# A change to a kernel

A Trainium2 kernel in Tile for eight cores. Each change is traced through the code before it is run; then its result is given, and at the end why.

## The inputs

From the reference program:

~~~python
kernel_name = 'mk_perceiver_d1_seqx_r2_023283'
~~~

The reference program's inputs, by name, type and shape, before any split over the cores:

~~~text
x: bfloat16 [64, 32, 512]
ctx_768: bfloat16 [64, 257, 384]
L0_xattn_Wq: bfloat16 [512, 1024]
L0_xattn_Wk: bfloat16 [384, 1024]
L0_xattn_Wv: bfloat16 [384, 1024]
L0_xattn_Wo: bfloat16 [1024, 512]
L0_xattn_bo: bfloat16 [512]
L0_attn_Wq: bfloat16 [512, 1024]
L0_attn_Wk: bfloat16 [512, 1024]
L0_attn_Wv: bfloat16 [512, 1024]
L0_attn_Wo: bfloat16 [1024, 512]
L0_attn_rel_bias_emb: bfloat16 [32, 16]
L0_ffn_clip_x: bfloat16 [1]
L0_ffn_clip_down: bfloat16 [1]
L0_ffn_w_gate: bfloat16 [1408, 512]
L0_ffn_w_up: bfloat16 [1408, 512]
L0_ffn_w_down: bfloat16 [512, 1408]
~~~

## The kernel

This version passes the check below.

~~~python
import contextlib
import math
import ml_dtypes
import numpy as np
import concourse.tile as tile
from concourse import mybir
from concourse.replica_groups import get_cc_xor_peer_info
BF = mybir.dt.bfloat16
F32 = mybir.dt.float32
AF = mybir.ActivationFunctionType
OP = mybir.AluOpType
AX = mybir.AxisListType
GROUPS = [list(range(8))]
MAGIC = 12582912.0
OFF = 1536.0
F16 = mybir.dt.float16
def input_shard_spec():
    a = ("core_a", "core_b", "hbm")
    return {
        "x": (a, None, None),
        "ctx_768": (a, None, None),
        "L0_ffn_w_gate": (a, None),
        "L0_ffn_w_up": (a, None),
        "L0_ffn_w_down": (a, None),
    }
def _bucket(rp):
    nb = 16
    out = nb if rp > 0 else 0
    n = abs(rp)
    max_exact = nb // 2
    if n < max_exact:
        return out + n
    v = max_exact + int(
        np.float32(np.log(np.float32(n) / np.float32(max_exact)))
        / np.float32(math.log(128 / max_exact))
        * np.float32(nb - max_exact)
    )
    return out + min(v, nb - 1)
def _consts():
    ident = np.eye(128, dtype=np.float32)
    p = np.arange(128)
    bsel = (p[:, None] % 32 == np.arange(32)[None, :]).astype(np.float32)
    m4 = (p[:, None] // 32 == np.arange(4)[None, :]).astype(np.float32)
    mb = (p[:, None] % 4 == np.arange(4)[None, :]).astype(np.float32)
    m16 = ((p[:, None] // 4) % 16 == np.arange(16)[None, :]).astype(np.float32)
    oh = np.zeros((128, 64), np.float32)
    for m in range(63):
        oh[_bucket(31 - m), m] = 1.0
    rep = np.zeros((128, 128), np.float32)
    rep[0:32] = (np.arange(32)[:, None] == np.arange(128)[None, :] % 32)
    return np.concatenate([ident, bsel, m4, mb, m16, oh, rep], axis=1)
def kernel(tc: tile.TileContext, ins: dict, outs: list) -> None:
    nc = tc.nc
    out = outs[0]
    V, S, T, G = nc.vector, nc.scalar, nc.tensor, nc.gpsimd
    cn = _consts()
    cd = nc.inline_tensor(cn.astype(ml_dtypes.bfloat16), name="cpack")
    cf = nc.inline_tensor(np.eye(128, dtype=np.float32), name="cident")
    NCN = cn.shape[1]
    pools = []
    def enter(p):
        v = p.__enter__()
        pools.append(p)
        return v
    W = enter(tc.sbuf_pool(name="w", bufs=1))
    K = enter(tc.sbuf_pool(name="k", bufs=2))
    D = enter(tc.tile_pool(name="d", bufs=1, space=tile.bass.MemoryType.DRAM))
    PP = enter(tc.psum_pool(name="pp", bufs=1))
    BANKS = {"s": 3, "t": 1, "u": 2, "b": 2}
    streams = {"pre": "ub", "w": "ssst", "mid": "b", "A": "b", "A2": "bbt", "B": "susus", "F": "susbsubt"}
    turn = dict.fromkeys(streams, 0)
    def pa(shape, dt=F32, name="pa", st="mid", tag=None):
        if tag is None:
            tag = streams[st][turn[st] % len(streams[st])]
            turn[st] += 1
        return PP.tile(shape, dt, tag=tag, name=name, bufs=BANKS[tag])
    pid = nc.sync.partition_id()
    wz = W.tile([128, 512], BF, name="wz", tag="wz")
    G.memset(wz[:], 0.0)
    def warm(n, w=512, tag=None):
        p = pa([128, 512], name="pwarm", st="pre", tag=tag)
        for _ in range(n):
            T.matmul(out=p[:, 0:w], lhsT=wz[:, 0:128], rhs=wz[:, 0:w], start=True, stop=True)
    S.preload_act_table_set("exp_and_others")
    warm(13)
    early = W.tile([128, 12288], BF, name="early", tag="early")
    wq = early[:, 0:4096].rearrange("p (k c) -> p k c", k=4)
    wk = early[:, 4096:7168].rearrange("p (k c) -> p k c", k=3)
    wkT = early[:, 7168:10240].rearrange("p (j d) -> p j d", j=8)
    qT = early[:, 10240:12288].rearrange("p (j t) -> p j t", j=8)
    x_sb = W.tile([128, 2, 512], BF, name="x_sb")
    nc.sync.dma_start(out=x_sb[:], in_=ins["x"].rearrange("(n b) s d -> (b s) n d", n=2))
    cst = W.tile([128, NCN], BF, name="cst")
    nc.scalar.dma_start(out=cst[:], in_=cd[:, :])
    ident = cst[:, 0:128]
    bsel = cst[:, 128:160]
    m4 = cst[:, 160:164]
    mb = cst[:, 164:168]
    m16 = cst[:, 168:184]
    ohr = cst[:, 184:248]
    rep = cst[:, 248:376]
    def wsrc(key):
        return ins[key].rearrange("(k p) c -> p k c", p=128)
    def wload(key, kchunks, cols, name, tag=None):
        t = W.tile([128, kchunks, cols], BF, name=name, tag=tag or name)
        nc.sync.dma_start(out=t[:], in_=wsrc(key))
        return t
    for i in range(2):
        nc.sync.dma_start(out=wq[:, 2 * i:2 * i + 2, :], in_=wsrc("L0_xattn_Wq")[:, 2 * i:2 * i + 2, :])
    for i in range(3):
        nc.sync.dma_start(out=wk[:, i:i + 1, :], in_=wsrc("L0_xattn_Wk")[:, i:i + 1, :])
    ctx = ins["ctx_768"]
    ctxn = W.tile([128, 8, 2, 384], BF, name="ctxn", tag="ctxn")
    ctxl = W.tile([8, 384], BF, name="ctxl")
    nc.scalar.dma_start(out=ctxl[:], in_=ctx[:, 256, :])
    def ctx_load(b):
        nc.sync.dma_start(out=ctxn[:, b:b + 2], in_=ctx[b:b + 2, 0:256, :].rearrange("b (p k) d -> p b k d", k=2))
    ctx_load(0)
    raw = W.tile([128, 2048], BF, name="raw", tag="raw")
    wr = raw[0:88, :].rearrange("p (n h) -> p n h", n=4)
    wg_r = wr[:, 0:2, :]
    wu_r = wr[:, 2:4, :]
    nc.sync.dma_start(out=wg_r, in_=ins["L0_ffn_w_gate"].rearrange("(n p) h -> p n h", p=88))
    nc.sync.dma_start(out=wu_r, in_=ins["L0_ffn_w_up"].rearrange("(n p) h -> p n h", p=88))
    for b in range(2, 8, 2):
        ctx_load(b)
    wv = wload("L0_xattn_Wv", 3, 1024, "wv")
    wo = wload("L0_xattn_Wo", 8, 512, "wo", tag="wo")
    bo = W.tile([128, 512], BF, name="bo")
    nc.scalar.dma_start(out=bo[:], in_=ins["L0_xattn_bo"][:].partition_broadcast(128))
    identf = W.tile([128, 128], F32, name="identf")
    nc.scalar.dma_start(out=identf[:], in_=cf[:, :])
    clips = W.tile([128, 2], BF, name="clips")
    nc.scalar.dma_start(out=clips[:, 0:1], in_=ins["L0_ffn_clip_x"][:].partition_broadcast(128))
    nc.scalar.dma_start(out=clips[:, 1:2], in_=ins["L0_ffn_clip_down"][:].partition_broadcast(128))
    emb = W.tile([32, 16], BF, name="emb")
    nc.scalar.dma_start(out=emb[:], in_=ins["L0_attn_rel_bias_emb"][:, :])
    aq = wload("L0_attn_Wq", 4, 1024, "aq")
    ak = wload("L0_attn_Wk", 4, 1024, "ak")
    av = wload("L0_attn_Wv", 4, 1024, "av")
    ao = wload("L0_attn_Wo", 8, 512, "ao")
    wd_r = W.tile([64, 1, 1408], BF, name="wd_r", tag="x3")
    nc.sync.dma_start(out=wd_r[:, 0, :], in_=ins["L0_ffn_w_down"][:, :])
    nhalf = W.tile([128, 2], F32, name="nhalf")
    G.memset(nhalf[:], -0.5)
    offs = W.tile([128, 1], F32, name="offs")
    G.memset(offs[:], OFF)
    plm = []
    for tt in range(2):
        t = W.tile([128, 4, 32], BF, name=f"plm{tt}")
        G.memset(t[:], 0.0)
        plm.append(t)
    def ln_stats(xt, nm):
        st = K.tile([128, 6], F32, name="st" + nm, bufs=1)
        mv = K.tile([128, 2], F32, name="mv" + nm, bufs=1)
        ve = K.tile([128, 1], F32, name="ve" + nm, bufs=1)
        rs = K.tile([128, 1], F32, name="rs" + nm, bufs=1)
        V.bn_stats(out=st[:], in_=xt)
        V.bn_aggr(out=mv[:], in_=st[:])
        V.tensor_scalar_add(ve[:], mv[:, 1:2], 1e-5)
        G.tensor_tensor(out=rs[:], in0=ve[:], in1=nhalf[:, 0:1], op=OP.pow)
        return mv[:, 0:1], rs[:]
    def cp(eng, dst, src):
        if eng is S:
            S.copy(out=dst, in_=src)
        else:
            V.tensor_copy(dst, src)
    def transpose_to(dst, src, eng, st, n=4):
        p = pa([128, n, 128], BF, name="ptr", st=st)
        for k in range(n):
            T.transpose(out=p[:, k, :], in_=src[:, k * 128:(k + 1) * 128], identity=ident)
        cp(eng, dst, p[:])
    xnT = W.tile([128, 4, 256], BF, name="xnT", tag="xnT")
    for tt in range(2):
        mu, rs = ln_stats(x_sb[:, tt, :], f"a{tt}")
        xn = K.tile([128, 512], BF, name="xn", tag=f"xn{tt}", bufs=1)
        V.tensor_scalar(out=xn[:], in0=x_sb[:, tt, :], scalar1=mu, scalar2=rs, op0=OP.subtract, op1=OP.mult)
        transpose_to(xnT[:, :, tt * 128:(tt + 1) * 128], xn, (V, S)[tt], "pre")
    xs = {}
    def make_q(half, jq, st):
        ts = slice(half * 128, half * 128 + 128)
        p = pa([128, 4, 128], name="pq", st=st)
        for jj in range(4):
            j = jq * 4 + jj
            for k in range(4):
                xs["q"] = T.matmul(out=p[:, jj, :], lhsT=wq[:, k, j * 128:(j + 1) * 128], rhs=xnT[:, k, ts], start=(k == 0), stop=(k == 3))
        if jq:
            S.mul(out=qT[:, jq * 4:jq * 4 + 4, ts], in_=p[:], mul=0.125)
        else:
            V.tensor_scalar_mul(qT[:, jq * 4:jq * 4 + 4, ts], p[:], 0.125)
    make_q(0, 0, "pre")
    make_q(0, 1, "pre")
    for j2 in range(4):
        p = pa([128, 2, 384], BF, name="pwk", st="w")
        for jj in range(2):
            j = j2 * 2 + jj
            for c in range(3):
                with tc.issue_after(xs["q"].ins):
                    T.transpose(out=p[:, jj, c * 128:(c + 1) * 128], in_=wk[:, c, j * 128:(j + 1) * 128], identity=ident)
        cp(S if j2 % 2 else V, wkT[:, 2 * j2:2 * j2 + 2, :], p[:])
    gT = W.tile([128, 3, 8, 16, 32], BF, name="gT", tag="gT")
    def make_g(qt, cs, st):
        for c in cs:
            pp = [pa([128, 8, 2, 32], name=f"pg{par}", st=st) for par in range(2)]
            last = None
            for j in range(8):
                for par in (1, 0):
                    r = slice(par * 64, par * 64 + 64)
                    with tc.issue_after(last.ins) if last else contextlib.nullcontext():
                        mm = T.matmul(out=pp[par][:, j].rearrange("p b s -> p (b s)"), lhsT=wkT[r, j, c * 128:(c + 1) * 128], rhs=qT[r, j, qt * 64:qt * 64 + 64], start=True, stop=True)
                    if j == 0:
                        last = mm
            for par in range(2):
                dst = gT[:, c, 2 * qt:2 * qt + 2].rearrange("p b (j q) s -> p q j b s", q=2)[:, par]
                cp(S if par or c == 1 else V, dst, pp[par][:])
    ctxT = W.tile([128, 8, 3, 257], BF, name="ctxT", tag="ctxT")
    ctxlR = W.tile([128, 3, 2, 16, 4], BF, name="ctxlR")
    def ctx_last():
        pl = pa([128, 3, 8], BF, name="pctl", tag="t")
        for c in range(3):
            T.transpose(out=pl[:, c, :], in_=ctxl[:, c * 128:(c + 1) * 128], identity=ident[0:8, 0:8])
        V.tensor_copy(ctxT[:, :, :, 256].rearrange("p b c -> p c b"), pl[:])
        ctxlT = W.tile([128, 3, 8], BF, name="ctxlT")
        V.tensor_copy(ctxlT[:], pl[:])
        for c in range(3):
            G.tensor_copy(ctxlR[:, c], ctxlT[:, c].rearrange("p (t b) -> p t b", t=2).unsqueeze(2).to_broadcast((128, 2, 16, 4)))
    def ctx_t(b):
        p = pa([128, 3, 256], BF, name="pct", tag="t" if b < 1 else "b")
        for c in range(3):
            for k in range(2):
                T.transpose(out=p[:, c, k * 128:(k + 1) * 128], in_=ctxn[:, b, k, c * 128:(c + 1) * 128], identity=ident)
        cp(S if b % 2 else V, ctxT[:, b, :, 0:256], p[:])
    plast = [W.tile([128, 4, 4], BF, name=f"plast{tt}") for tt in range(2)]
    def x_scores(u):
        b, g = divmod(u, 4)
        ps = pa([128, 512], name="ps", tag="s")
        for c in range(3):
            T.matmul(out=ps[:, 0:257], lhsT=gT[:, c, b, 4 * g:4 * g + 4, :].rearrange("p h s -> p (h s)"), rhs=ctxT[:, b, c, :], start=(c == 0), stop=(c == 2))
        nm = K.tile([128, 1], F32, name="nm", tag="nm", bufs=4)
        xs["mx"] = V.tensor_reduce(out=nm[:], in_=ps[:, 0:257], axis=AX.X, op=OP.max, negate=True)
        sm = K.tile([128, 1], F32, name="sm", tag="sm", bufs=4)
        P = K.tile([128, 258], BF, name="P", tag="P", bufs=6)
        xs["exp"] = S.activation(out=P[:, 0:257], in_=ps[:, 0:257], func=AF.Exp, bias=nm[:], accum_out=sm[:])
        xs[u] = (P, sm)
    def x_norm(u):
        b, g = divmod(u, 4)
        P, sm = xs[u]
        ri = K.tile([128, 1], F32, name="ri", tag="ri", bufs=4)
        V.reciprocal(ri[:], sm[:])
        G.tensor_scalar(out=P[:, 0:257], in0=P[:, 0:257], scalar1=ri[:], scalar2=1.0, op0=OP.mult, op1=OP.mult)
        xs["norm"] = G.tensor_copy(plast[b // 4][:, g:g + 1, b % 4], P[:, 256:257])
    def x_trans(u):
        b, g = divmod(u, 4)
        P = xs.pop(u)[0]
        if g == 0:
            xs["pt"] = pa([128, 2, 512], BF, name="ppt", tag="t")
        pt = xs["pt"]
        for k in range(2):
            T.transpose(out=pt[:, k, g * 128:(g + 1) * 128], in_=P[:, k * 128:(k + 1) * 128], identity=ident)
        if g == 3:
            ptS = K.tile([128, 2, 512], BF, name="ptS", tag="ptS")
            xs["cp"] = V.tensor_copy(ptS[:], pt[:])
            xs["ptS", b] = ptS
    def x_pv(b, c):
        ptS = xs["ptS", b]
        pu = pa([128, 512], name="pu", tag="u")
        for k in range(2):
            T.matmul(out=pu[:], lhsT=ctxn[:, b, k, c * 128:(c + 1) * 128], rhs=ptS[:, k, :], start=(k == 0), stop=(k == 1))
        cp(V if c == 1 else S, gT[:, c, b], pu[:].rearrange("p (h s) -> p h s", h=16))
    qq = W.tile([128, 2048], BF, name="qq", tag="qq")
    qg = qq[0:88, 0:1024].rearrange("p (n h) -> p n h", n=2)
    qu = qq[0:88, 1024:2048].rearrange("p (n h) -> p n h", n=2)
    scl = {}
    def wquant_steps(src, q, np_, n, f, nm, parts):
        mp = W.tile([np_, n, parts], F32, name="mp" + nm)
        sc = W.tile([np_, n], F32, name="sc" + nm)
        iv = W.tile([np_, n], F32, name="iv" + nm)
        scl[nm] = sc
        w = f // parts
        def peak(i, k):
            V.tensor_reduce(out=mp[:, i, k:k + 1], in_=src[:, i, k * w:(k + 1) * w], axis=AX.X, op=OP.max, apply_absolute_value=True)
        def scales():
            V.tensor_reduce(out=sc[:], in_=mp[:], axis=AX.X, op=OP.max)
            V.tensor_scalar_mul(sc[:], sc[:], 1.0 / 127.0)
            V.reciprocal(iv[:], sc[:])
        def piece(i, f0, fw):
            qf = K.tile([128, 256], F32, name="qf", tag="qf", bufs=3)
            G.tensor_scalar(out=qf[0:np_, 0:fw], in0=src[:, i, f0:f0 + fw], scalar1=iv[:, i:i + 1], scalar2=MAGIC, op0=OP.mult, op1=OP.add)
            G.tensor_scalar(out=q[:, i, f0:f0 + fw], in0=qf[0:np_, 0:fw], scalar1=-MAGIC, scalar2=1.0, op0=OP.add, op1=OP.mult)
        steps = [("mx", lambda i=i, k=k: peak(i, k)) for i in range(n) for k in range(parts)]
        steps.append(("mx", scales))
        steps += [("norm", lambda i=i, f0=f0: piece(i, f0, min(256, f - f0))) for i in range(n) for f0 in range(0, f, 256)]
        return steps
    def pinned(key, f):
        with tc.issue_after(xs[key].ins):
            f()
    mine_gu = W.tile([128, 2, 4, 176], BF, name="mine_gu")
    mine_d = W.tile([128, 11, 64], BF, name="mine_d")
    ms = D.tile([352], F32, name="ms")
    msd = D.tile([64], F32, name="msd")
    alls = D.tile([8, 352], F32, name="alls")
    alld = D.tile([8, 64], F32, name="alld")
    sflat = D.tile([2, 1408], F32, name="sflat")
    def ffn_tr():
        for a, q in ((0, qg), (1, qu)):
            p = pa([128, 4, 176], BF, name="pwg")
            for hc in range(4):
                for n in range(2):
                    T.transpose(out=p[:, hc, n * 88:(n + 1) * 88], in_=q[:, n, hc * 128:(hc + 1) * 128], identity=ident[0:88, 0:88])
            V.tensor_copy(mine_gu[:, a], p[:])
        nc.sync.dma_start(out=ms[0:176].rearrange("(n p) -> p n", p=88), in_=scl["g"][:])
        nc.sync.dma_start(out=ms[176:352].rearrange("(n p) -> p n", p=88), in_=scl["u"][:])
    ffw = {}
    def ffn_gather():
        w_gu = W.tile([128, 2, 4, 8, 176], BF, name="w_gu", tag="early")
        with tc.collective(replica_groups=GROUPS, shared_outs=[w_gu[:], alls[:]], sems=2) as cc:
            s0, s2 = cc.sems
            i2 = cc.remote_dma_broadcast_einops(alls[:].flatten(), ms[:], remote_sem=s2, repeat="R c -> S (R c)")
            i0 = cc.remote_dma_broadcast_einops(w_gu[:], mine_gu[:], remote_sem=s0, repeat="R p a h i -> S p a h R i")
            cc.wait_inc(s2, i2, acquire=[alls[:]])
            cc.wait_inc(s0, i0, acquire=[w_gu[:]])
        for a in range(2):
            nc.sync.dma_start(out=sflat[a].rearrange("(r j) -> r j", r=8), in_=alls[:, a * 176:(a + 1) * 176])
        sgu = W.tile([128, 2, 11], F32, name="sgu")
        for a in range(2):
            nc.sync.dma_start(out=sgu[:, a, :], in_=sflat[a].rearrange("(c p) -> p c", p=128))
        ffw["gu"], ffw["sgu"] = w_gu, sgu
    def ffn_down():
        qd = wd_r
        p = pa([128, 11, 64], BF, name="pwd", st="A")
        for c in range(11):
            T.transpose(out=p[:, c, :], in_=qd[:, 0, c * 128:(c + 1) * 128], identity=ident[0:64, 0:64])
        cp(S, mine_d[:], p[:])
        nc.sync.dma_start(out=msd[:].rearrange("(p n) -> p n", n=1), in_=scl["d"][:])
        w_dn = W.tile([128, 8, 11, 64], BF, name="w_dn")
        with tc.collective(replica_groups=GROUPS, shared_outs=[w_dn[:], alld[:]], sems=2) as cc:
            s1, s2 = cc.sems
            i2 = cc.remote_dma_broadcast_einops(alld[:].flatten(), msd[:], remote_sem=s2, repeat="R c -> S (R c)")
            i1 = cc.remote_dma_broadcast_einops(w_dn[:], mine_d[:], remote_sem=s1, repeat="R p c h -> S p R c h")
            ffw["sent"] = cc.last_trigger
            cc.wait_inc(s2, i2, acquire=[alld[:]])
            cc.wait_inc(s1, i1, acquire=[w_dn[:]])
        sdn = W.tile([128, 512], F32, name="sdn")
        nc.sync.dma_start(out=sdn[:], in_=alld[:].flatten().partition_broadcast(128))
        ffw["dn"], ffw["sdn"] = w_dn, sdn
    vl = W.tile([128, 16, 64], BF, name="vl")
    bias = W.tile([128, 2, 8, 32], BF, name="bias")
    xb = W.tile([128, 2, 512], F32, name="xb", tag="xb")
    x1T = W.tile([128, 4, 256], BF, name="x1T", tag="xnT")
    mxa = W.tile([128, 2], F32, name="mxa")
    def make_vl(n):
        p = pa([128, 4, 64], name="pvl")
        for c in range(3):
            T.matmul(out=p[:].rearrange("p h j -> p (h j)"), lhsT=ctxlR[:, c].rearrange("p t h b -> p (t h b)"), rhs=wv[:, c, n * 256:(n + 1) * 256], start=(c == 0), stop=(c == 2))
        V.tensor_tensor(out=vl[:, n * 4:(n + 1) * 4, :], in0=p[:], in1=m16[:, n * 4:(n + 1) * 4].unsqueeze(2).to_broadcast((128, 4, 64)), op=OP.mult)
    def make_bias():
        pb = pa([32, 32, 16], name="pbias")
        for k in range(32):
            T.matmul(out=pb[:, k, :], lhsT=ohr[0:32, 31 - k:63 - k], rhs=emb[:], start=True, stop=True)
        b32 = W.tile([32, 2, 8, 32], BF, name="b32")
        S.copy(out=b32[:].rearrange("p q j k -> p k j q"), in_=pb[:].rearrange("p k (j q) -> p k j q", q=2))
        pb2 = pa([128, 512], name="pbias2")
        T.matmul(out=pb2[:], lhsT=rep[0:32, :], rhs=b32[:].rearrange("p q j k -> p (q j k)"), start=True, stop=True)
        S.copy(out=bias[:].rearrange("p q j k -> p (q j k)"), in_=pb2[:])
    x2 = xb
    x3 = W.tile([128, 2, 512], F32, name="x3", tag="x3")
    def outproj(tt):
        st = "AB"[tt]
        am = W.tile([128, 4, 4, 4], BF, name=f"am{tt}")
        for g in range(4):
            V.tensor_tensor(out=am[:, g], in0=plast[tt][:, g, :].unsqueeze(1).to_broadcast((128, 4, 4)), in1=m4.unsqueeze(2).to_broadcast((128, 4, 4)), op=OP.mult)
        r = slice(tt * 64, tt * 64 + 64)
        p = pa([128, 4, 32], name="ppl", st=st)
        T.matmul(out=p[r], lhsT=am[:].rearrange("p g h b -> p (g h b)"), rhs=bsel.unsqueeze(1).to_broadcast((128, 4, 32)), start=True, stop=True)
        xs["plm"] = V.tensor_tensor(out=plm[tt][r], in0=p[r], in1=mb[r].unsqueeze(2).to_broadcast((64, 4, 32)), op=OP.mult)
        oT = W.tile([128, 8, 128], BF, name=f"oT{tt}")
        for jq in range(2):
            p = pa([128, 4, 128], name="po", st=st)
            for jj in range(4):
                j = jq * 4 + jj
                T.matmul(out=p[:, jj, :], lhsT=vl[:, 2 * j:2 * j + 2, :].rearrange("p h j -> p (h j)"), rhs=plm[tt][:].rearrange("p b s -> p (b s)"), start=(jj == 0), stop=False, skip_group_check=True)
            for c in range(3):
                for jj in range(4):
                    j = jq * 4 + jj
                    for hh in range(2):
                        h = 2 * j + hh
                        T.matmul(out=p[hh * 64:(hh + 1) * 64, jj, :].rearrange("p (b s) -> p b s", b=4), lhsT=wv[:, c, h * 64:(h + 1) * 64], rhs=gT[:, c, tt * 4:tt * 4 + 4, h, :], start=False, stop=(c == 2), skip_group_check=True)
            cp(S if jq else V, oT[:, jq * 4:jq * 4 + 4, :], p[:])
        x1 = xb[:, tt, :]
        st6 = K.tile([128, 2, 6], F32, name=f"stb{tt}", bufs=1)
        mv = K.tile([128, 2], F32, name=f"mvb{tt}", bufs=1)
        ve = K.tile([128, 1], F32, name=f"veb{tt}", bufs=1)
        rs = K.tile([128, 1], F32, name=f"rsb{tt}", bufs=1)
        for n in range(2):
            cs = slice(n * 256, n * 256 + 256)
            p = pa([128, 256], name="px1", st=st)
            for j in range(8):
                T.matmul(out=p[:], lhsT=oT[:, j, :], rhs=wo[:, j, cs], start=(j == 0), stop=(j == 7))
            V.tensor_tensor(out=x1[:, cs], in0=p[:], in1=x1[:, cs], op=OP.add)
            V.bn_stats(out=st6[:, n, :], in_=x1[:, cs])
        V.bn_aggr(out=mv[:], in_=st6[:].rearrange("p n s -> p (n s)"))
        V.tensor_scalar_add(ve[:], mv[:, 1:2], 1e-5)
        G.tensor_tensor(out=rs[:], in0=ve[:], in1=nhalf[:, 0:1], op=OP.pow)
        xn = K.tile([128, 512], BF, name="xn", tag=f"xn{tt}", bufs=1)
        p = pa([128, 4, 128], BF, name="ptr", st=st)
        for n in range(2):
            cs = slice(n * 256, n * 256 + 256)
            xs["xn", tt] = V.tensor_scalar(out=xn[:, cs], in0=x1[:, cs], scalar1=mv[:, 0:1], scalar2=rs[:], op0=OP.subtract, op1=OP.mult)
            for k in range(2 * n, 2 * n + 2):
                T.transpose(out=p[:, k, :], in_=xn[:, k * 128:(k + 1) * 128], identity=ident)
            cp(V if tt and n else S, x1T[:, 2 * n:2 * n + 2, tt * 128:(tt + 1) * 128], p[:, 2 * n:2 * n + 2])
    sa = {}
    def sa_scores(tt):
        st = ("A", "B")[tt]
        el = V if tt else G
        qkv = W.tile([128, 3, 1024], BF, name=f"qkv{tt}", tag="qq" if tt else "raw")
        q2 = qkv[:, 0, :].rearrange("p (j t) -> p j t", j=8)
        k2 = qkv[:, 1, :].rearrange("p (j t) -> p j t", j=8)
        v2 = qkv[:, 2, :]
        ts = slice(tt * 128, (tt + 1) * 128)
        o2 = W.tile([128, 8, 128], BF, name=f"o2{tt}", tag=f"oT{tt}")
        eTs = {}
        nj = 2 if tt else 4
        nh = 2 * nj
        for ch in range(8 // nj):
            j0 = ch * nj
            js = slice(j0, j0 + nj)
            for dst, w in ((q2, aq), (k2, ak)):
                p = pa([128, nj, 128], name="pqk", st=st)
                for jj in range(nj):
                    for k in range(4):
                        T.matmul(out=p[:, jj, :], lhsT=w[:, k, (j0 + jj) * 128:(j0 + jj + 1) * 128], rhs=x1T[:, k, ts], start=(k == 0), stop=(k == 3))
                S.copy(out=dst[:, js, :], in_=p[:])
            tg = f"{tt}{ch}"
            sb = K.tile([128, nj, 2, 32], F32, name="sb2", tag="sb" + tg, bufs=1)
            nm = K.tile([128, nj, 2], F32, name="nm2", tag="nm2" + tg, bufs=1)
            pss = []
            for par in range(2):
                p = pa([128, nj, 32], name="ps2", st=st)
                pss.append(p)
                r = slice(par * 64, par * 64 + 64)
                T.matmul(out=p[:], lhsT=ident, rhs=bias[:, par, js, :], start=True, stop=False, skip_group_check=True)
                for jj in range(nj):
                    for bb in range(4):
                        t0 = bb * 32
                        T.matmul(out=p[bb * 32:(bb + 1) * 32, jj, :], lhsT=q2[r, j0 + jj, t0:t0 + 32], rhs=k2[r, j0 + jj, t0:t0 + 32], start=False, stop=True, tile_position=(par * 64, bb * 32), skip_group_check=True)
                V.tensor_reduce(out=nm[:, :, par], in_=p[:], axis=AX.X, op=OP.max, negate=True)
            sbv = sb[:].rearrange("p j q k -> p (j q) k")
            for par in range(2):
                V.tensor_tensor(out=sb[:, :, par, :], in0=pss[par][:], in1=nm[:, :, par].unsqueeze(2).to_broadcast((128, nj, 32)), op=OP.add)
            e = K.tile([128, nh, 32], BF, name="e2", tag="e" + tg, bufs=1)
            xs["exp", tt] = S.activation(out=e[:], in_=sbv, func=AF.Exp)
            sm = K.tile([128, nh], F32, name="sm2", tag="sm2" + tg, bufs=1)
            V.tensor_reduce(out=sm[:], in_=e[:], axis=AX.X, op=OP.add)
            ri = K.tile([128, nh], F32, name="ri2", tag="ri2" + tg, bufs=1)
            V.reciprocal(ri[:], sm[:])
            el.tensor_tensor(out=e[:], in0=e[:], in1=ri[:].unsqueeze(2).to_broadcast((128, nh, 32)), op=OP.mult)
            eT = K.tile([128, nh, 32], BF, name="eT", tag="eT" + tg, bufs=1)
            V.transpose(out=eT[:].rearrange("p h k -> p (h k)"), in_=e[:].rearrange("p h k -> p (h k)"))
            for i in range(nh):
                eTs[2 * j0 + i] = eT[:, i, :]
        sa[tt] = (v2, o2, eTs)
    def sa_v(tt, ns=(0, 1)):
        st = ("A2", "B")[tt]
        v2, o2, eTs = sa[tt]
        ts = slice(tt * 128, (tt + 1) * 128)
        for n in ns:
            p = pa([128, 512], name="pv", st=st)
            for k in range(4):
                T.matmul(out=p[:], lhsT=x1T[:, k, ts], rhs=av[:, k, n * 512:(n + 1) * 512], start=(k == 0), stop=(k == 3))
            for i in range(2):
                S.copy(out=v2[:, n * 512 + i * 256:n * 512 + i * 256 + 256], in_=p[:, i * 256:(i + 1) * 256])
    def sa_out(tt, hf):
        st = ("A2", "B")[tt]
        v2, o2, eTs = sa[tt]
        for bb in range(4):
            r = slice(bb * 32, bb * 32 + 32)
            p = pa([128, 4, 32], name="po2", st=st)
            for hh in range(8):
                h = hf * 8 + hh
                T.matmul(out=p[(h % 2) * 64:(h % 2) * 64 + 64, hh // 2, :], lhsT=v2[r, h * 64:(h + 1) * 64], rhs=eTs[h][r], start=True, stop=True, tile_position=(bb * 32, (h % 2) * 64))
            dst = o2[:, hf * 4:hf * 4 + 4, bb * 32:bb * 32 + 32]
            if tt and hf and bb % 2 == 0:
                V.tensor_copy(dst, p[:])
            else:
                xs["o2", tt] = S.copy(out=dst, in_=p[:])
    px2 = {}
    def out2(tt, jh):
        o2 = sa[tt][1]
        if jh == 0:
            px2[tt] = [pa([128, 256], name="px2", tag="b" if tt or n == 0 else "t") for n in range(2)]
        for n in range(2):
            for j in range(jh * 4, jh * 4 + 4):
                xs["px2"] = T.matmul(out=px2[tt][n][:], lhsT=o2[:, j, :], rhs=ao[:, j, n * 256:n * 256 + 256], start=(j == 0), stop=(j == 7))
    def post2(tt):
        st = K.tile([128, 2, 6], F32, name=f"stc{tt}", bufs=1)
        mv = K.tile([128, 2], F32, name=f"mvc{tt}", bufs=1)
        ve = K.tile([128, 1], F32, name=f"vec{tt}", bufs=1)
        rs_ = K.tile([128, 1], F32, name=f"rsc{tt}", bufs=1)
        for n in range(2):
            cs, p = slice(n * 256, n * 256 + 256), px2[tt][n]
            with tc.issue_after(xs["xn", 1].ins):
                V.tensor_tensor(out=x2[:, tt, cs], in0=p[:], in1=x2[:, tt, cs], op=OP.add)
            V.bn_stats(out=st[:, n, :], in_=x2[:, tt, cs])
        V.bn_aggr(out=mv[:], in_=st[:].rearrange("p n s -> p (n s)"))
        V.tensor_scalar_add(ve[:], mv[:, 1:2], 1e-5)
        with tc.issue_after(ffw["sent"].ins):
            G.tensor_tensor(out=rs_[:], in0=ve[:], in1=nhalf[:, 0:1], op=OP.pow)
        mu, rs = mv[:, 0:1], rs_[:]
        V.tensor_scalar(out=x3[:, tt, :], in0=x2[:, tt, :], scalar1=mu, scalar2=None, op0=OP.subtract)
        mc = K.tile([128, 1], F32, name=f"mc{tt}", bufs=1)
        V.tensor_reduce(out=mc[:], in_=x3[:, tt, :], axis=AX.X, op=OP.max, apply_absolute_value=True)
        if tt == 0:
            V.tensor_tensor(out=mxa[:, 0:1], in0=mc[:], in1=rs, op=OP.mult)
        else:
            V.scalar_tensor_tensor(out=mxa[:, 1:2], in0=mc[:], scalar=rs, in1=mxa[:, 0:1], op0=OP.mult, op1=OP.max)
        S.activation(out=x3[:, tt, :], in_=x3[:, tt, :], func=AF.Copy, scale=rs)
    ctx_t(0)
    ctx_last()
    make_g(0, (0, 1, 2), "pre")
    sg = W.tile([128, 2], F32, name="sg")
    sgrow = W.tile([1, 2, 128], F32, name="sgrow")
    def make_sg():
        with tc.issue_after(xs["exp"].ins), tc.issue_after(xs["cp"].ins):
            S.activation(out=sg[:], in_=clips[:], func=AF.Tanh, scale=0.5)
            V.tensor_scalar(out=sg[:], in0=sg[:], scalar1=1.0, scalar2=0.5 / 127.0, op0=OP.add, op1=OP.mult)
            V.tensor_copy(sgrow[:], sg[0:1, :].unsqueeze(2).to_broadcast((1, 2, 128)))
    def make_xb():
        for tt in range(2):
            G.tensor_tensor(out=xb[:, tt, :], in0=x_sb[:, tt, :], in1=bo[:], op=OP.add)
    extra = {
        0: [lambda: ctx_t(1)], 3: [lambda: ctx_t(2)], 5: [lambda: ctx_t(3)],
        9: [lambda: ctx_t(4)], 13: [lambda: ctx_t(5)],
        16: [ffn_tr, ffn_gather], 17: [lambda: ctx_t(6)], 21: [lambda: ctx_t(7)],
        20: [make_bias], 22: [make_xb], 24: [lambda: outproj(0)], 26: [make_sg], 28: [lambda: sa_scores(0)],
    }
    for qt, u0 in ((1, 2), (2, 9), (3, 17)):
        for c in range(3):
            extra.setdefault(u0 + c, []).append(lambda qt=qt, c=c: make_g(qt, (c,), "mid"))
    for jq in range(2):
        extra.setdefault(5 + 2 * jq, []).append(lambda jq=jq: make_q(1, jq, "mid"))
    for n in range(4):
        extra.setdefault((14, 15, 18, 19)[n], []).append(lambda n=n: pinned("mx", lambda: make_vl(n)))
    gs = wquant_steps(wg_r, qg, 88, 2, 512, "g", 1)
    us = wquant_steps(wu_r, qu, 88, 2, 512, "u", 1)
    ds = wquant_steps(wd_r[:], wd_r, 64, 1, 1408, "d", 4)
    for steps, u0 in ((gs, 2), (us, 8), (ds, 15)):
        for i, f in enumerate(steps):
            extra.setdefault(u0 + i, []).insert(0, lambda f=f: pinned(*f))
    extra.setdefault(26, []).append(ffn_down)
    for u in range(32 + 8):
        if u < 32:
            x_scores(u)
        if 0 <= u - 1 < 32:
            x_norm(u - 1)
        if 0 <= u - 3 < 32:
            x_trans(u - 3)
        if u >= 7 and (u - 7) % 4 < 3 and (u - 7) // 4 < 8:
            x_pv((u - 7) // 4, (u - 7) % 4)
        for f in extra.get(u, ()):
            f()
    outproj(1)
    sa_scores(1)
    sa_v(0)
    for hf in range(2):
        sa_out(0, hf)
    sa_v(1)
    sa_out(1, 0)
    for hf in range(2):
        out2(0, hf)
    post2(0)
    out2(1, 0)
    sa_out(1, 1)
    out2(1, 1)
    post2(1)
    with tc.issue_after(xs["exp", 1].ins), tc.issue_after(xs["o2", 1].ins):
        S.preload_act_table(AF.Silu)
    w_gu, w_dn, sgu, sdn = ffw["gu"], ffw["dn"], ffw["sgu"], ffw["sdn"]
    def global_scale(mx, idx):
        m1 = mx
        if idx:
            m1 = W.tile([128, 1], F32, name="m1")
            V.tensor_reduce(out=m1[:], in_=mx, axis=AX.X, op=OP.max)
            m1 = m1[:]
        pt = pa([1, 128], name="pmt", st="F")
        tr = T.transpose(out=pt[:], in_=m1, identity=identf[:])
        with tc.issue_after(tr.ins):
            if idx == 0:
                px3_t(1)
            warm(6 if idx else 3, 384)
        m3 = W.tile([1, 1], F32, name=f"m3{idx}")
        V.tensor_reduce(out=m3[:], in_=pt[:], axis=AX.X, op=OP.max)
        allm = W.tile([1, 8, 1], F32, name=f"allm{idx}")
        with tc.collective(replica_groups=GROUPS, shared_outs=[allm[:]], sems=1) as cc:
            (sx,) = cc.sems
            inc = cc.remote_dma_broadcast_einops(allm[:], m3[:], remote_sem=sx, repeat="R p f -> S p R f")
            cc.wait_inc(sx, inc, acquire=[allm[:]])
        pb_ = pa([128, 8], name="pmb", st="F")
        mm = T.matmul(out=pb_[:], lhsT=sgrow[:, idx, :], rhs=allm[:].rearrange("p r f -> p (r f)"), start=True, stop=True)
        with tc.issue_after(mm.ins):
            warm(4, 256) if idx else warm(6, 384)
        sc = W.tile([128, 1], F32, name=f"gsc{idx}")
        V.tensor_reduce(out=sc[:], in_=pb_[:], axis=AX.X, op=OP.max)
        iv = W.tile([128, 1], F32, name=f"giv{idx}")
        V.reciprocal(iv[:], sc[:])
        return sc, iv
    x3T = W.tile([128, 4, 256], F32, name="x3T", tag="raw")
    def px3_t(tt):
        px3 = pa([128, 4, 128], name="px3", tag="s")
        for c in range(4):
            T.transpose(out=px3[:, c, :], in_=x3[:, tt, c * 128:(c + 1) * 128], identity=identf[:])
        S.copy(out=x3T[:, :, tt * 128:(tt + 1) * 128], in_=px3[:])
    with tc.issue_after(xs["px2"].ins):
        warm(8, 512)
    px3_t(0)
    sx, ix = global_scale(mxa[:, 1:2], 0)
    xqT = W.tile([128, 4, 256], BF, name="xqT", tag="xnT")
    def clamp(o, t):
        V.tensor_scalar(out=t, in0=t, scalar1=OFF + 127.0, scalar2=OFF - 128.0, op0=OP.min, op1=OP.max)
        return V.tensor_scalar(out=o, in0=t, scalar1=-OFF, scalar2=None, op0=OP.add)
    xqh = K.tile([128, 4, 256], F16, name="xqh", tag="xqh", bufs=1)
    for c in (1, 2):
        S.activation(out=xqh[:, c, :], in_=x3T[:, c, :], func=AF.Identity, scale=ix[:], bias=offs[:])
    for c in (0, 3):
        V.tensor_scalar(out=xqh[:, c, :], in0=x3T[:, c, :], scalar1=ix[:], scalar2=OFF, op0=OP.mult, op1=OP.add)
        last = clamp(xqT[:, c, :], xqh[:, c, :])
        if c == 0:
            for c in (1, 2):
                clamp(xqT[:, c, :], xqh[:, c, :])
    gc = W.tile([128, 2, 11], F32, name="gc")
    with tc.issue_after(last.ins):
        V.tensor_scalar(out=gc[:], in0=sgu[:], scalar1=sx[:], scalar2=None, op0=OP.mult)
    hT = W.tile([128, 11, 256], F32, name="hT", tag="ctxT")
    mxh = W.tile([128, 11], F32, name="mxh")
    wf = w_gu[:].rearrange("p a h r i -> p a h (r i)")
    for c in range(11):
        p = [pa([128, 256], name=f"pgu{a}", st="F") for a in range(2)]
        for a in range(2):
            for k in range(4):
                T.matmul(out=p[a][:], lhsT=wf[:, a, k, c * 128:(c + 1) * 128], rhs=xqT[:, k, :], start=(k == 0), stop=(k == 3))
        th = K.tile([128, 256], F32, name="th", tag="f1", bufs=5)
        S.activation(out=th[:], in_=p[0][:], func=AF.Silu, scale=gc[:, 0, c:c + 1])
        V.scalar_tensor_tensor(out=hT[:, c, :], in0=p[1][:], scalar=gc[:, 1, c:c + 1], in1=th[:], op0=OP.mult, op1=OP.mult)
        V.tensor_reduce(out=mxh[:, c:c + 1], in_=hT[:, c, :], axis=AX.X, op=OP.max, apply_absolute_value=True)
    warm(3, 384)
    sh, ih = global_scale(mxh[:], 1)
    hq = W.tile([128, 11, 256], BF, name="hq", tag="wo")
    hh = W.tile([128, 11, 256], F16, name="hh", tag="ctxn")
    def scaled(eng, tt, c0, n):
        ts = slice(tt * 128, tt * 128 + 128)
        h, o = hT[:, c0:c0 + n, ts], hh[:, c0:c0 + n, ts]
        if eng is S:
            S.activation(out=o, in_=h, func=AF.Identity, scale=ih[:], bias=offs[:])
        else:
            eng.tensor_scalar(out=o, in0=h, scalar1=ih[:], scalar2=OFF, op0=OP.mult, op1=OP.add)
    def clamped(tt, c0, n, eng=V):
        ts = slice(tt * 128, tt * 128 + 128)
        t, o = hh[:, c0:c0 + n, ts], hq[:, c0:c0 + n, ts]
        if eng is V:
            return clamp(o, t)
        G.tensor_scalar(out=t, in0=t, scalar1=OFF + 127.0, scalar2=OFF - 128.0, op0=OP.min, op1=OP.max)
        G.tensor_scalar(out=o, in0=t, scalar1=-OFF, scalar2=1.0, op0=OP.add, op1=OP.mult)
    scaled(S, 0, 2, 4)
    scaled(G, 0, 9, 2)
    scaled(V, 0, 0, 2)
    clamped(0, 0, 2)
    clamped(0, 2, 4)
    scaled(V, 0, 6, 3)
    done = clamped(0, 6, 3)
    clamped(0, 9, 2, G)
    scaled(S, 1, 0, 6)
    with tc.issue_after(done.ins):
        clamped(1, 0, 6)
        scaled(V, 1, 6, 5)
        clamped(1, 6, 5)
    every = W.tile([128, 2, 2, 8, 256], BF, name="every", tag="gT")
    NPC = 4
    ev = every[:]
    with tc.collective(replica_groups=GROUPS, shared_outs=[every[:]], sems=NPC + 1) as cc:
        for i in range(NPC):
            tt, n = divmod(i, 2)
            cs = slice(n * 256, (n + 1) * 256)
            p = pa([128, 256], name="py", tag="s")
            for c in range(11):
                T.matmul(out=p[:].rearrange("p (r h) -> p r h", r=4), lhsT=hq[:, c, tt * 128:(tt + 1) * 128], rhs=w_dn[:, n * 4:(n + 1) * 4, c, :], start=(c == 0), stop=(c == 10))
            t1 = K.tile([128, 256], F32, name="y1", tag="f1", bufs=5)
            V.scalar_tensor_tensor(out=t1[:], in0=p[:], scalar=sh[:], in1=sdn[:, cs], op0=OP.mult, op1=OP.mult)
            V.tensor_tensor(out=ev[:, tt, n, 0, :], in0=t1[:], in1=x2[:, tt, cs], op=OP.add)
        for arm in tc.SwitchCoreId([mybir.EngineType.Pool], n=256):
            rank = arm.logical % 8
            first = arm.logical - rank
            peers = {r: get_cc_xor_peer_info(first + r, r, node_id_4=arm.node_id_4) for r in range(1, 8)}
            if rank:
                to = peers[rank]
                for i in range(NPC):
                    tt, n = divmod(i, 2)
                    cc.remote_dma(ev[:, tt, n, rank, :], ev[:, tt, n, 0, :], remote_sem=cc.sems[i], local_sem=cc.sems[NPC], pid=to.peer_pid, routing_id=to.peer_routing_id, dma_engine_mask=to.peer_dma_mask)
                cc.wait_inc(cc.sems[NPC], NPC * to.peer_dma_mask.bit_count(), acquire_for_writing=[ev[:, :, :, 0, :]], block_collective=True)
            else:
                cc.wait_entry_barrier(synchronizes=[ev[:, :, :, 7, :]])
                for i in range(NPC):
                    tt, n = divmod(i, 2)
                    cc.wait_inc(cc.sems[i], sum(p.peer_dma_mask.bit_count() for p in peers.values()), acquire=[ev[:, tt, n, 1:8]])
    dst = out.rearrange("(r t b) s (n c) -> (b s) t n r c", r=8, t=2, n=2)
    for i in range(NPC):
        tt, n = divmod(i, 2)
        with tc.If(pid == 0):
            nc.sync.dma_start(out=dst[:, tt, n], in_=ev[:, tt, n])
    for p_ in reversed(pools):
        p_.__exit__(None, None, None)
~~~

## The check

Each version is built for the chip and then run in the instruction-level simulator with its race detector on. The run must end, and the outputs must be finite and agree with the reference within bounds. A version can fail by a data race, a semaphore race, a deadlock, NaN or inf, wrong values, a read of memory that it has not written, or a refusal by the build. The simulator fills memory that was never written with NaN and refuses most reads of bytes that still belong to an earlier tile. Tile gives a tile its slot at its first write; tiles of one tag take their slots in the order in which the code first writes them, while other ready work may be reordered; a deadlock over slots is found when the kernel is built. The race detector takes semaphore waits and drains, with what follows from them, as order. Queue order serves between TensorE's matmuls and transposes, except in the row-tile case below; on another engine it does not order a compute instruction's write after an earlier compute instruction's read, whatever the distance. It also counts as data races, when nothing orders them, two engines on one PSUM bank and 32-partition quadrant, reads included; two matmuls from different row tiles of one tiling mode into one bank and quadrant; and two Pool instructions in which different Q7 cores both read or both write the same 16 partitions, the cores being counted from each operand's start partition. A wait on an engine's compute instruction covers its earlier compute instructions. Most reads of SBUF or PSUM bytes last written under another tensor's name are refused, padding included.

## Change 1, to the kernel above

~~~diff
--- before.py
+++ after.py
@@ -488,7 +488,7 @@
     def out2(tt, jh):
         o2 = sa[tt][1]
         if jh == 0:
-            px2[tt] = [pa([128, 256], name="px2", tag="b" if tt or n == 0 else "t") for n in range(2)]
+            px2[tt] = [pa([128, 256], name="px2", tag=("tu", "bb")[tt][n]) for n in range(2)]
         for n in range(2):
             for j in range(jh * 4, jh * 4 + 4):
                 xs["px2"] = T.matmul(out=px2[tt][n][:], lhsT=o2[:, j, :], rhs=ao[:, j, n * 256:n * 256 + 256], start=(j == 0), stop=(j == 7))
@@ -531,8 +531,8 @@
     extra = {
         0: [lambda: ctx_t(1)], 3: [lambda: ctx_t(2)], 5: [lambda: ctx_t(3)],
         9: [lambda: ctx_t(4)], 13: [lambda: ctx_t(5)],
-        16: [ffn_tr, ffn_gather], 17: [lambda: ctx_t(6)], 21: [lambda: ctx_t(7)],
-        20: [make_bias], 22: [make_xb], 24: [lambda: outproj(0)], 26: [make_sg], 28: [lambda: sa_scores(0)],
+        16: [ffn_tr, ffn_gather], 17: [lambda: ctx_t(6)], 21: [lambda: ctx_t(7), make_xb],
+        20: [make_bias], 22: [lambda: outproj(0)], 27: [make_sg], 25: [lambda: sa_scores(0)], 31: [lambda: sa_v(0)],
     }
     for qt, u0 in ((1, 2), (2, 9), (3, 17)):
         for c in range(3):
@@ -561,16 +561,15 @@
             f()
     outproj(1)
     sa_scores(1)
-    sa_v(0)
     for hf in range(2):
         sa_out(0, hf)
     sa_v(1)
     sa_out(1, 0)
+    out2(1, 0)
+    sa_out(1, 1)
     for hf in range(2):
         out2(0, hf)
     post2(0)
-    out2(1, 0)
-    sa_out(1, 1)
     out2(1, 1)
     post2(1)
     with tc.issue_after(xs["exp", 1].ins), tc.issue_after(xs["o2", 1].ins):
~~~

### Trace

1. Hunks in order. (a) `out2`: `px2[0]` moves from tags b,t to t,u; `px2[1]` stays b,b. (b) `extra`: `make_xb` 22→21, `outproj(0)` 24→22, `make_sg` 26→27, `sa_scores(0)` 28→25, and `sa_v(0)` enters at 31. (c) Tail: `sa_v(0)` is removed, and `out2(1, 0)` and `sa_out(1, 1)` move before both `out2(0, hf)` calls. No shape, semaphore or SBUF tile is new.

2. Tags. BANKS gives s 3, t 1, u 2, b 2, which is 8 banks. `("tu", "bb")[tt][n]` yields t and u for tt=0, b and b for tt=1. From `out2(1, 0)` both b slots are held until `post2(1)` reads them. Does anything traced in between ask for b? `sa_out(1, 1)` draws four tiles from stream B = "susus", so s and u only. `out2(0, 0)` draws t and u. `post2(0)` and `out2(1, 1)` draw nothing. No request for b falls in the window.

3. Slots t and u for `px2[0]`. The t users just before are the `ppt` tiles, whose last copy is at g == 3 of u=31 (trip 34), and the t turns of `sa_out(0, ..)`, each drained by `S.copy`. The u users just before are `sa_out(1, ..)` tiles, also drained by copies. With two u slots, one held by `px2[0][1]` until `post2(0)`, nothing before that read needs a second. The `warm(8, 512)` that follows is traced after `post2(1)`, so whichever of u or b it draws is released by an earlier reader.

4. Accumulation over the split of `out2(1, ..)`. j=0..3 run with start at j == 0, then `sa_out(1, 1)` and `out2(0, ..)` run, then j=4..7 with stop at 7. The Trainium skill's PSUM page says `first_mm` clears the whole bank over the quadrants written. The intervening starts land in s, u and t banks, so the b partial sums keep their bits.

5. Operands of the reordered tail. `out2(1, 0)` reads `o2[:, 0:4]`, written by `sa_out(1, 0)` just before. `out2(1, 1)` reads 4:8, written by `sa_out(1, 1)`. `out2(0, ..)` follows all of `sa_out(0, ..)`. `xs["px2"]` still ends at `out2(1, 1)`. `post2(0)` writes `mxa[:, 0:1]` before `post2(1)` reads it.

6. Does `outproj(0)` at 22 see finished inputs? `plast[0]` needs u=0..15, and `x_norm(15)` is called at 16. `gT` for batch 3 comes from `x_pv(3, 0..2)` at trips 19, 20, 21. `make_vl` runs at 14, 15, 18, 19. `make_xb` at 21 precedes it. `x1T` shares tag xnT with `xnT`, whose last reader is `make_q(1, 1)` at 7. All are traced earlier, so Tile's dependences cover them.

7. `sa_scores(0)` at 25: `bias` is made at 20 and `x1T` half 0 at 22. `qkv0` takes tag raw. The u pieces finish at 8+6 = 14, and g pieces at 8, so raw can be released. The d steps number 4+1+6 = 11, at 15..25; the last is inserted ahead of `sa_scores(0)`, and `ffn_down` at 26 finds them complete.

8. b pressure within the loop. `make_g` pairs end at 19, `make_bias` at 20 and `ctx_t(7)` at 21. `outproj(0)` then takes its b tiles, each drained by its own copy, add or multiply. `sa_scores(0)` holds two `ps2` tiles until the subtracting adds, then proceeds. `pwd` at 26 waits for one of those and drains through `cp(S, ...)`. `sa_v(0)` at 31 takes A2 turns 0 and 1, b and b, drained by `S.copy`. Turn order inside A2 is unchanged, because `sa_v(0)` still precedes `sa_out(0, ..)`. No circular wait forms.

9. `sa_v(0)` at 31 reads `sa[0]`, set at 25, and fills `v2` before `sa_out(0, ..)`. `make_sg` at 27 finds `xs["exp"]` from `x_scores(27)` and `xs["cp"]` from trip 26; its `sgrow` is read only in `global_scale`. `ffw["sent"]` is still set at 26, before `post2`.

10. Pool neighbours: `make_xb`, the rsqrt pow and the softmax multiply on G all start at partition 0, so each Q7 core keeps its own 16 partitions. Their order against the collectives is alike on all cores, and `sa_scores(0)` now simply precedes the down broadcast. No wait was removed.

11. Weighing: the riskiest access is the pair of b banks held across `sa_out(1, 1)`, closed by `"B": "susus"`; next is `outproj(0)` two trips earlier, closed by `x_pv(3, 2)` at trip 21. No fault was found, and the forecast is a pass.

Verdict before the run: it passes the check (chance of passing: 90 in 100).

### Result

The version passed the check.

## Why change 1 passed

A near version read memory that it had not written, or went out of bounds:

~~~text
concourse.bass_interp.WorkerFailure: Worker process crashed during simulation: 2 (exit code 1), 3 (exit code 1), 4 (exit code 1), 5 (exit code 1), 6 (exit code 1), 7 (exit code 1)
Worker 2 raised RuntimeError: Attempt to read data for sbuf tensor ctxT_277 (id: 40) accessed memory that's partially uninitialized
(The other workers' errors are in this exception's `raised`, and on stderr.)
~~~

From that version to this one:

~~~diff
--- before.py
+++ after.py
@@ -532,6 +532,6 @@
         0: [lambda: ctx_t(1)], 3: [lambda: ctx_t(2)], 5: [lambda: ctx_t(3)],
         9: [lambda: ctx_t(4)], 13: [lambda: ctx_t(5)],
-        16: [ffn_tr, ffn_gather], 17: [lambda: ctx_t(6)], 20: [lambda: ctx_t(7)],
-        20: [make_bias], 21: [make_xb], 22: [lambda: outproj(0)], 27: [make_sg], 25: [lambda: sa_scores(0)], 31: [lambda: sa_v(0)],
+        16: [ffn_tr, ffn_gather], 17: [lambda: ctx_t(6)], 21: [lambda: ctx_t(7), make_xb],
+        20: [make_bias], 22: [lambda: outproj(0)], 27: [make_sg], 25: [lambda: sa_scores(0)], 31: [lambda: sa_v(0)],
     }
     for qt, u0 in ((1, 2), (2, 9), (3, 17)):
~~~

Each key of the `extra` literal appears once: 0, 3, 5, 9, 13, 16, 17, 21, 20, 22, 27, 25, 31. So `21: [lambda: ctx_t(7), make_xb]` survives, and `ctx_t(7)` fills `ctxT[:, 7, :, 0:256]` at trip 21, seven trips before `x_scores(28)` (b=7, g=0) reads `rhs=ctxT[:, b, c, :]`, 257 columns.

The near version wrote key 20 twice: `20: [lambda: ctx_t(7)]`, then `20: [make_bias]`. A Python dict literal keeps the later value, so `ctx_t(7)` was never called. For batch 7 only column 256 was written, by `ctx_last`, which copies that column for all eight batches. The other 256 columns of each chunk stayed unwritten. The message fits: a read of `ctxT_277` that is "partially uninitialized". It does not name the reading instruction; `x_scores(28)`, the first read of batch 7, is likely. `make_bias` still ran there, and in the literal `make_xb` had key 21 to itself.

The deciding rule, last duplicate key wins, is Python's and shows in the code; the refusal comes from the message. The later `setdefault` calls append or insert into lists and drop nothing.

On a chip. No chip run of this version is shown, and a pass in the simulator leaves that open.

The trace in hindsight. The forecast was right. Step 11 rested it mainly on step 2: `px2[1]` holds both b slots while `sa_out(1, 1)` draws only s and u. What is missing is a check of the rewritten `extra` literal for repeated keys: step 8 places "`ctx_t(7)` at 21" without confirming that the entry survives or that it writes batch 7 before `x_scores(28)`. The pass settles the slot doubts of steps 2, 3 and 8 for the build, and the early reads of steps 6 and 7 for the simulator. No step rested on left-out lines.

To carry over. When a change moves entries in a dict literal that schedules work by trip, check that every key occurs once, and that each writer is still called before the first read of its slice.
